# A change to a kernel

A Trainium2 kernel in Tile. Each change is traced through the code before it is run; then its result is given, and at the end why.

## The inputs

The reference program's inputs, by name, type and shape:

~~~text
x: float32 [3327, 256]
adj: float32 [3327, 3327]
L0_gnn_W1: float32 [64, 256]
L0_gnn_W2: float32 [64, 64]
L0_gnn_W3: float32 [64, 256]
L0_gnn_U1: float32 [2, 256, 256]
L0_gnn_U2: float32 [2, 256, 256]
L0_gnn_ln_g: float32 [256]
L0_gnn_ln_b: float32 [256]
L1_gnn_W_proj: float32 [256, 256]
L1_gnn_b_proj: float32 [256]
L1_gnn_W_gcn: float32 [256, 256]
L1_gnn_b_gcn: float32 [256]
L2_gnn_W: float32 [256, 256]
L2_gnn_a: float32 [512]
L3_gnn_W: float32 [256, 256]
L3_gnn_a: float32 [512, 1]
~~~

## The kernel

This version passes the check below. Parts that the changes do not touch are left out, as marked.

~~~python
import math
from contextlib import ExitStack
import concourse.bass as bass
import concourse.tile as tile
from concourse import bass_isa, mybir
from concourse.masks import make_identity
from concourse._compat import with_exitstack
F32 = mybir.dt.float32
BF16 = mybir.dt.bfloat16
I32 = mybir.dt.int32
U8 = mybir.dt.uint8
AF = mybir.ActivationFunctionType
ALU = mybir.AluOpType
AX = mybir.AxisListType
PSUM = bass.MemoryType.PSUM
DRAM = bass.MemoryType.DRAM
P = 128
N = 3327
NT = 26
NP = NT * P
LAST = N - (NT - 1) * P
D = 256
DA = 64
XW = D + 2
I8 = mybir.dt.int8
HB = NT // 2
QB = [range(0, 7), range(7, 14), range(14, 20), range(20, 26)]
SUB = 1664
ROUNDS = 5
JB = 4
FG = 3
ALPHA = 4.5
ALPHA_LAST = 5.5
ONE = 2.0**23
LOG = ONE / math.log(2)
HALF_CHUNKS = [(0, 512), (512, 512), (1024, 512), (1536, 128)]
LAST_ROWS = [(0, LAST - LAST % 16), (LAST - LAST % 16, LAST)]
EPS = 1e-5
TOP_P = 0.9
TOP_K = 700
NEG = -9000000000000000.0
SLOPE = 0.2
GROUP = 3
CHUNKS = [(c, min(512, NP - c)) for c in range(0, NP, 512)]
QUADS = [list(range(j, min(j + 4, NT))) for j in range(0, NT, 4)]
def rows_of(it):
    return P if it < NT - 1 else LAST
# ... lines 48 to 71 left out
):
    nc = tc.nc
    const = ctx.enter_context(tc.tile_pool(name="const", bufs=1))
    small = ctx.enter_context(tc.tile_pool(name="small", bufs=4))
    ps_bufs = {}
    dram = ctx.enter_context(tc.tile_pool(name="dram", bufs=1, space=DRAM))
    ident = const.tile([P, P], F32, name="ident")
    make_identity(nc, ident)
    def ps_big():
        return ps_bufs["pool"].tile([P, 512], F32, tag="big", bufs=ps_bufs["big"], name="ps_big")
    def ps_small():
        return ps_bufs["pool"].tile([P, 512], F32, tag="small", bufs=ps_bufs["small"], name="ps_small")
    def ps_out():
        return ps_bufs["pool"].tile([P, D], F32, tag="out", bufs=2, name="ps_out")
    def bcast_row(ap, n, name, pool):
        t = pool.tile([P, n], F32, name=name)
        nc.sync.dma_start(t, bass.AP(tensor=ap.tensor, offset=ap.offset, ap=[[0, P], [1, n]]))
        return t
    def load_kxn(ap, name, pool):
        t = pool.tile([P, 2, D], F32, name=name)
        nc.sync.dma_start(t, ap.rearrange("(c p) n -> p c n", p=P))
        return t
    def row_t(src, pool, tag, bufs):
        ps = ps_small()
        for c in range(2):
            nc.tensor.transpose(ps[:, c * P : (c + 1) * P], src[:, c * P : (c + 1) * P], ident)
        t = pool.tile([P, 2, P], F32, tag=tag, bufs=bufs, name=tag)
        nc.scalar.copy(t.rearrange("p c r -> p (c r)"), ps[:, :D])
        return t
    def stats_of(dst, src):
        st = small.tile([P, 6], F32, name="bn_st")
        nc.vector.bn_stats(st, src)
        nc.vector.bn_aggr(dst, st)
    def rstd_all(mv, pool, name):
        r = pool.tile([P, NT], F32, name=name)
        nc.vector.tensor_scalar(r, mv[:, :, 1], EPS, None, ALU.add)
        nc.scalar.activation(r, r, AF.Sqrt)
        nc.vector.reciprocal(r, r)
        return r
    def normed(dst, src, mv, rstd, it, relu):
        nc.vector.tensor_scalar(dst, src, mv[:, it, 0:1], rstd[:, it : it + 1], ALU.subtract, ALU.mult)
        if relu:
            nc.vector.tensor_scalar(dst, dst, 0.0, None, ALU.max)
    def weighted_rows(w, wt_pool, rhs, ps, engines):
        for n, quad in enumerate(QUADS):
# ... lines 117 to 119 left out
            wt = wt_pool.tile([P, 512], F32, tag="wt", bufs=3, name="wt")
# ... lines 121 to 129 left out
    def keep_ties(val, t, mthr_of, eq, cs, accum=None):
        nc.vector.tensor_scalar(eq, val, t, None, ALU.is_equal)
        mthr = mthr_of(val)
        nc.vector.tensor_tensor_scan(cs, eq, eq, 0.0, ALU.add, ALU.max)
        nc.vector.scalar_tensor_tensor(eq, cs, mthr, eq, ALU.is_lt, ALU.mult)
        nc.vector.scalar_tensor_tensor(val, eq, t, val, ALU.mult, ALU.add, accum_out=accum)
    zz_d = dram.tile([NP, D], F32, name="zz_d")
    xf_d = dram.tile([NP, D], F32, name="xf_d")
    def layer0_general(l0):
        wp = l0.enter_context(tc.tile_pool(name="l0w", bufs=1))
        xp = l0.enter_context(tc.tile_pool(name="l0x", bufs=2))
        pp = l0.enter_context(tc.tile_pool(name="l0p", bufs=4))
        ap_ = l0.enter_context(tc.tile_pool(name="l0adj", bufs=3))
        jp = l0.enter_context(tc.tile_pool(name="l0junk", bufs=1))
        tp = l0.enter_context(tc.tile_pool(name="l0t", bufs=2))
        sp = l0.enter_context(tc.tile_pool(name="l0s", bufs=2))
        w1s = wp.tile([P, 2, DA], F32, name="w1s")
        nc.sync.dma_start(w1s, w1t.rearrange("(c p) n -> p c n", p=P))
        w2s = wp.tile([DA, 2 * DA], F32, name="w2s")
        w3s = wp.tile([P, 2, 2 * DA], F32, name="w3s")
# ... lines 150 to 152 left out
        u1s = wp.tile([P, 2, 2, D], F32, name="u1s")
        u2s = wp.tile([P, 2, 2, D], F32, name="u2s")
# ... lines 155 to 157 left out
        rr = wp.tile([P, NT], F32, name="rr")
        kt = wp.tile([P, NP], F32, name="kt")
        def x_tile(name):
            return xp.tile([P, NT, XW], F32, tag="x", name=name)
# ... lines 162 to 166 left out
        mv = wp.tile([P, NT, 2], F32, name="mv0")
        for it in range(NT):
            stats_of(mv[:, it, :], h[:, it, :D])
        rstd = rstd_all(mv, wp, "rstd0")
        def keys_of(xt, s, it):
            ps = ps_small()
            for c in range(2):
                nc.tensor.matmul(ps[:, :P], w3s[:, c, :], xt[:, c, :], start=(c == 0), stop=(c == 1))
            b = s * DA
            nc.scalar.copy(kt[b : b + DA, it * P : (it + 1) * P], ps[b : b + DA, :P])
        for it in range(NT):
# ... lines 178 to 180 left out
        def neighbours(s, it, xf):
            acc = ps_bufs["pool"].tile([P, XW], F32, tag="acc", name="acc")
            w = XW if s == 0 else D
            for hb in range(2):
                blk = ap_.tile([P, HB, P], F32, tag="blk", name="blk")
# ... lines 186 to 195 left out
            row = tp.tile([P, D], F32, tag="xf_row", name="xf_row")
# ... lines 197 to 200 left out
        def probabilities(s, it, xa):
# ... lines 202 to 205 left out
            t1 = tp.tile([DA, P], F32, tag="t1", name="t1")
# ... lines 207 to 209 left out
            q = tp.tile([P, P], F32, tag="q", name="q")
            nc.scalar.copy(q, ps[:, :P])
            p = pp.tile([P, NP], F32, tag="p", name="p")
# ... lines 213 to 219 left out
            nmax = small.tile([P, 1], F32, name="nmax")
            nc.vector.tensor_reduce(nmax, p[:, :N], AX.X, ALU.max, negate=True)
            z = small.tile([P, 1], F32, name="z")
            nc.scalar.activation(p[:, :N], p[:, :N], AF.Exp, bias=nmax, accum_out=z)
            nc.gpsimd.memset(p[:, N:], 0.0)
            nc.vector.reciprocal(z, z)
            nc.vector.tensor_scalar(p, p, z, None, ALU.mult)
            return p
        def nucleus(ps_, on_act, between):
            g = len(ps_)
            t = sp.tile([P, GROUP], F32, tag="t", name="t")
            cand = sp.tile([P, GROUP], F32, tag="cand", name="cand")
            ncand = sp.tile([P, GROUP], F32, tag="ncand", name="ncand")
            f = sp.tile([P, GROUP], F32, tag="f", name="f")
            pm = sp.tile([P, GROUP], F32, tag="pm", name="pm")
            base = sp.tile([P, GROUP], F32, tag="base", name="base")
            ga = sp.tile([P, GROUP], F32, tag="ga", name="ga")
            sa = sp.tile([P, GROUP], F32, tag="sa", name="sa")
            nc.vector.memset(t, 2.0**-16)
            def mass(i):
                junk = jp.tile([P, NP], BF16, tag="junk_v", name="junk_v")
                nc.vector.scalar_tensor_tensor(
                    junk, ps_[i], cand[:, i : i + 1], ps_[i], ALU.is_ge, ALU.mult, accum_out=f[:, i : i + 1]
                )
            def mass_act(i):
                c = slice(i, i + 1)
                for func, acc in ((AF.Relu, ga), (AF.Sign, sa)):
                    junk = jp.tile([P, NP], BF16, tag="junk_a", name="junk_a")
                    nc.scalar.activation(junk, ps_[i], func, bias=ncand[:, c], accum_out=acc[:, c])
            def mass_act_end(i):
                c = slice(i, i + 1)
                nc.vector.tensor_scalar(sa[:, c], sa[:, c], float(NP), 0.5, ALU.add, ALU.mult)
                nc.vector.scalar_tensor_tensor(f[:, c], sa[:, c], cand[:, c], ga[:, c], ALU.mult, ALU.add)
            def take(c):
                nc.vector.scalar_tensor_tensor(
                    pm[:, c], f[:, c], TOP_P, cand[:, c], ALU.is_ge, ALU.mult
                )
                nc.vector.tensor_tensor(t[:, c], t[:, c], pm[:, c], ALU.max)
            everything = slice(0, g)
            for r in range(27):
# ... lines 260 to 287 left out
        def keep_nucleus(p, t):
            def ties(val):
                sgt = small.tile([P, 1], F32, name="sgt")
                nc.vector.scalar_tensor_tensor(val, val, t, val, ALU.is_gt, ALU.mult, accum_out=sgt)
                rt = small.tile([P, 1], F32, name="rt")
                nc.vector.reciprocal(rt, t)
                nc.vector.tensor_scalar(sgt, sgt, -1.0, TOP_P, ALU.mult, ALU.add)
                nc.vector.tensor_scalar(sgt, sgt, rt, 1.0, ALU.mult, ALU.add)
                return sgt
            total = small.tile([P, 1], F32, name="total")
            eq = jp.tile([P, NP], BF16, tag="eq", name="eq")
            cs = jp.tile([P, NP], F32, tag="cs", name="cs")
            keep_ties(p, t, ties, eq, cs, accum=total)
            nc.vector.tensor_scalar(total, total, 1e-12, None, ALU.max)
            nc.vector.reciprocal(total, total)
            return total
        xa, xf = h, h
        groups = [list(range(i, min(i + GROUP, NT))) for i in range(0, NT, GROUP)]
        for s in range(2):
            xa_next = x_tile("xa1") if s == 0 else None
# ... lines 308 to 310 left out
            for tiles in groups:
                ps_ = [probabilities(s, it, xa) for it in tiles]
                xft = {}
                def between(r):
                    if r % 9 == 4 and r // 9 < len(tiles):
                        it = tiles[r // 9]
                        xft[it] = neighbours(s, it, xf)
                on_act = [len(tiles) - 1] if len(tiles) > 1 else []
                t = nucleus(ps_, on_act, between)
                for i, it in enumerate(tiles):
                    if s == 0:
                        base = h[:, it, :D]
                    else:
                        base = tp.tile([P, D], F32, tag="base", name="base_row")
                        nc.sync.dma_start(base, zz_d[it * P : (it + 1) * P, :])
                    norm = keep_nucleus(ps_[i], t[:, i : i + 1])
                    po = ps_out()
                    weighted_rows(ps_[i], tp, xa, po, ["act"])
                    if s == 0:
                        row = xa_next[:, it, :D]
                    else:
                        row = tp.tile([P, D], F32, tag="xa_row", name="xa_row")
                    nc.scalar.mul(row, po, norm)
                    xt = row_t(row, tp, "xt", 2)
                    pz = ps_small()
                    for k, (lhs, u) in enumerate(((xft[it], u1s), (xt, u2s))):
                        for c in range(2):
                            nc.tensor.matmul(
                                pz[:, :D], lhs[:, c, :], u[:, s, c, :],
                                start=(k == 0 and c == 0), stop=(k == 1 and c == 1),
                            )
                    zrow = tp.tile([P, D], F32, tag="zrow", name="zrow")
                    nc.vector.tensor_tensor(zrow, pz[:, :D], base, ALU.add)
                    nc.sync.dma_start(zz_d[it * P : (it + 1) * P, :], zrow)
                    if s == 0:
                        keys_of(xt, 1, it)
            xa = xa_next
    left = const.tile([P, 2, 2, NT], F32, name="left")
    def layer0(l0):
        wp = l0.enter_context(tc.tile_pool(name="f0w", bufs=1))
        xp = l0.enter_context(tc.tile_pool(name="f0x", bufs=2))
        ep = l0.enter_context(tc.tile_pool(name="f0e", bufs=2 * FG))
        mp = l0.enter_context(tc.tile_pool(name="f0m", bufs=1))
        ap_ = l0.enter_context(tc.tile_pool(name="f0adj", bufs=3))
        tp = l0.enter_context(tc.tile_pool(name="f0t", bufs=2))
        sp = l0.enter_context(tc.tile_pool(name="f0s", bufs=3))
        psf = l0.enter_context(tc.tile_pool(name="psum_f", bufs=1, space=PSUM))
        def ps_wide():
            return psf.tile([P, 2 * 512], F32, tag="wide", bufs=2, name="ps_wide")
        def ps_rows():
            return psf.tile([P, 512], F32, tag="rows", bufs=2, name="ps_rows")
        def ps_row():
            return psf.tile([P, D], F32, tag="row", bufs=2, name="ps_row")
        def turned(src, tag, bufs):
            ps = ps_row()
            for c in range(2):
                nc.tensor.transpose(ps[:, c * P : (c + 1) * P], src[:, c * P : (c + 1) * P], ident)
            t = tp.tile([P, 2, P], F32, tag=tag, bufs=bufs, name=tag)
            nc.scalar.copy(t.rearrange("p c r -> p (c r)"), ps)
            return t
        q_d = dram.tile([2, NT, DA, P], F32, name="q_d")
        w1s = wp.tile([DA, D], F32, name="w1s")
        nc.sync.dma_start(w1s, w1)
        w2s = wp.tile([DA, DA], F32, name="w2s")
        nc.sync.dma_start(w2s, w2t)
        wkq = wp.tile([P, 2, 2, P], F32, name="wkq")
        for f in range(2):
            nc.sync.dma_start(
                wkq[:, f, :, f * DA : (f + 1) * DA], w3t.rearrange("(c p) n -> p c n", p=P)
            )
        for c in range(2):
            ps = ps_row()
            nc.tensor.matmul(ps[:, :DA], w1s[:, c * P : (c + 1) * P], w2s, start=True, stop=True)
            for f in range(2):
                nc.scalar.copy(wkq[:, f, c, (1 - f) * DA : (2 - f) * DA], ps[:, :DA])
        one8 = wp.tile([P, 8], F32, name="one8")
        nc.vector.memset(one8, 1.0)
        rr = wp.tile([P, NT], F32, name="rr")
        kt = wp.tile([P, 2, NP // 2], F32, name="kt")
        below = mp.tile([P, NP], F32, name="below")
        junk = mp.tile([P, NP], I8, name="junk_a")
        def x_tile(name):
            return xp.tile([P, NT, XW], F32, tag="x", name=name)
        def u_tiles(s):
            pair = []
            for u, name in ((u1t, "u1s"), (u2t, "u2s")):
                t = wp.tile([P, 2, D], F32, tag=name, name=name)
                nc.sync.dma_start(t, u[s].rearrange("(c p) n -> p c n", p=P))
                pair.append(t)
            return pair
# ... lines 401 to 406 left out
        mv = wp.tile([P, NT, 2], F32, name="mv0")
        for it in range(NT):
            stats_of(mv[:, it, :], h[:, it, :D])
        rstd = rstd_all(mv, wp, "rstd0")
        def keys_of(xt, s, it):
            ps = ps_row()
            f, i = divmod(it, HB)
            for c in range(2):
                nc.tensor.matmul(ps[:, :P], wkq[:, f, c, :], xt[:, c, :], start=(c == 0), stop=(c == 1))
            b, o = f * DA, (1 - f) * DA
            nc.scalar.copy(kt[b : b + DA, s, i * P : (i + 1) * P], ps[b : b + DA, :P])
            qs = tp.tile([P, P], F32, tag="qs", name="qs")
            nc.scalar.copy(qs[o : o + DA, :], ps[o : o + DA, :P])
            nc.sync.dma_start(q_d[s, it], qs[o : o + DA, :])
        for it in range(NT):
# ... lines 422 to 424 left out
        def neighbours(s, it, xf):
            acc = ps_rows()
            w = XW if s == 0 else D
            for chunks in QB:
                n = len(chunks)
                blk = ap_.tile([P, 7, P], F32, tag="blk", name="blk")
# ... lines 431 to 440 left out
            row = tp.tile([P, D], F32, tag="xf_row", name="xf_row")
# ... lines 442 to 445 left out
        def group(s, tiles, xa, xf, xa_next, us):
            g = len(tiles)
            es, xft = [], {}
            def sm(name, n=1):
                return sp.tile([P, n, FG], F32, tag=name, name=name)
            z, nm = sm("z"), sm("nm")
            for i, it in enumerate(tiles):
                q = tp.tile([P, P], F32, tag="q", name="q")
                for f in range(2):
                    nc.sync.dma_start(q[f * DA : (f + 1) * DA, :], q_d[s, it])
                e = ep.tile([P, NP], F32, tag="e", name="e")
                mx = sp.tile([P, 5], F32, tag="mx", name="mx")
                for n, (c0, cw) in enumerate(HALF_CHUNKS):
                    pl = ps_wide()
                    for f in range(2):
                        nc.tensor.matmul(
                            pl[:, f * 512 : f * 512 + cw], q[f * DA : (f + 1) * DA, :],
                            kt[f * DA : (f + 1) * DA, s, c0 : c0 + cw], start=True, stop=True,
                        )
                    parts = [(slice(0, 2), cw, n)] if cw == 512 else [(0, cw, n), (1, cw - 1, n + 1)]
                    for f, w, k in parts:
                        nc.vector.tensor_scalar(
                            e.rearrange("p (f c) -> p f c", f=2)[:, f, c0 : c0 + w],
                            pl.rearrange("p (f c) -> p f c", f=2)[:, f, :w],
                            1.0, None, ALU.mult, ALU.max, accum_out=mx[:, k : k + 1],
                        )
                nc.vector.tensor_reduce(nm[:, 0, i : i + 1], mx, AX.X, ALU.max, negate=True)
                nc.scalar.activation(
                    e[:, :N], e[:, :N], AF.Exp, bias=nm[:, 0, i : i + 1], accum_out=z[:, 0, i : i + 1]
                )
                nc.gpsimd.memset(e[:, N:], 0.0)
                es.append(e)
                yield
            G = slice(0, g)
            Z = z[:, 0, G]
            lz, T, rz, u0, k, gr = sm("lz"), sm("T"), sm("rz"), sm("u0"), sm("k"), sm("gr")
            tc_ = sm("tc")
            v = sm("v", 4)
            x2, l1 = sm("x2", 4), sm("l1", 4)
            bq = sm("bq")
            nc.vector.tensor_scalar(T[:, 0, G], Z, TOP_P, None, ALU.mult)
            nc.vector.tensor_tensor(tc_[:, 0, G], Z, T[:, 0, G], ALU.subtract)
            for n in (0, 2):
                nc.vector.tensor_scalar(v[:, n, G], Z, TOP_P - 3e-5, None, ALU.mult)
            nc.vector.reciprocal(rz[:, 0, G], Z)
            nc.vector.tensor_scalar(lz[:, 0, G], Z.bitcast(I32), 1.0 / LOG, -127 / LOG * ONE - math.log(N), ALU.mult, ALU.add)
            nc.vector.tensor_scalar(k[:, 0, G], lz[:, 0, G], -0.25768432, 0.34, ALU.mult, ALU.max)
            nc.vector.tensor_scalar(k[:, 0, G], k[:, 0, G], -0.19, None, ALU.add)
            nc.vector.reciprocal(gr[:, 0, G], k[:, 0, G])
            nc.vector.scalar_tensor_tensor(gr[:, 0, G], gr[:, 0, G], 0.09, Z, ALU.mult, ALU.mult)
            nc.vector.tensor_scalar(u0[:, 0, G], lz[:, 0, G], 0.13432043, 1.83757898, ALU.mult, ALU.add)
            nc.vector.tensor_tensor(u0[:, 0, G], u0[:, 0, G], lz[:, 0, G], ALU.mult)
            c_bits = v[:, 3, G].bitcast(I32)
            nc.vector.tensor_scalar(
                c_bits, u0[:, 0, G], LOG, 127 * ONE + 0.54330429 * LOG, ALU.mult, ALU.add
            )
            for i in range(g):
                nc.vector.scalar_tensor_tensor(
                    below[:, :SUB], es[i][:, :SUB], v[:, 3, i : i + 1], es[i][:, :SUB],
                    ALU.is_lt, ALU.mult, accum_out=bq[:, 0, i : i + 1],
                )
            nc.vector.scalar_tensor_tensor(x2[:, 0, G], bq[:, 0, G], N / SUB, rz[:, 0, G], ALU.mult, ALU.mult)
            nc.vector.scalar_tensor_tensor(x2[:, 1, G], v[:, 3, G], ALPHA, rz[:, 0, G], ALU.mult, ALU.mult)
            nc.vector.tensor_scalar(x2[:, 1, G], x2[:, 1, G], 1.0 - TOP_P, None, ALU.add)
            nc.vector.tensor_scalar(x2[:, 0:2, G], x2[:, 0:2, G], 1e-3, 0.8, ALU.max, ALU.min)
            nc.vector.tensor_scalar(x2[:, 2:4, G], x2[:, 0:2, G], -1.0, 1.0, ALU.mult, ALU.add)
            nc.vector.tensor_copy(l1[:, :, G], x2[:, :, G].bitcast(I32))
            nc.vector.tensor_tensor(l1[:, 0:2, G], l1[:, 2:4, G], l1[:, 0:2, G], ALU.subtract)
            nc.vector.tensor_tensor(l1[:, 0, G], l1[:, 0, G], l1[:, 1, G], ALU.subtract)
            nc.vector.tensor_tensor(l1[:, 0, G], l1[:, 0, G], k[:, 0, G], ALU.mult)
            nc.vector.tensor_scalar(l1[:, 0, G], l1[:, 0, G], -1.5 * LOG, 1.5 * LOG, ALU.max, ALU.min)
            nc.vector.tensor_tensor(c_bits, c_bits, l1[:, 0, G], ALU.add)
            nc.vector.scalar_tensor_tensor(v[:, 3, G], T[:, 0, G], 1.0, v[:, 3, G], ALU.is_le, ALU.add)
            yield
            st = sm("st", 4)
            m, d = sm("m", 2), sm("d", 2)
            a1, a2, ncand, ga, sa = sm("a1"), sm("a2"), sm("ncand"), sm("ga"), sm("sa")
            for r in range(ROUNDS):
                on_act = list(range(g - 1 - r % 2, g)) if g > 1 else []
                A = slice(on_act[0], g) if on_act else None
                if on_act:
                    nc.vector.tensor_scalar(ncand[:, 0, A], v[:, 3, A], -1.0, None, ALU.mult)
                for i in on_act:
                    c = slice(i, i + 1)
                    nc.scalar.activation(junk, es[i], AF.Relu, bias=ncand[:, 0, c], accum_out=ga[:, 0, c])
                    nc.scalar.activation(junk, es[i], AF.Sign, bias=ncand[:, 0, c], accum_out=sa[:, 0, c])
                for i in range(g):
                    if i not in on_act:
                        nc.vector.scalar_tensor_tensor(
                            below, es[i], v[:, 3, i : i + 1], es[i], ALU.is_ge, ALU.mult,
                            accum_out=v[:, 1, i : i + 1],
                        )
                if on_act:
                    nc.vector.scalar_tensor_tensor(sa[:, 0, A], sa[:, 0, A], float(NP), v[:, 3, A], ALU.add, ALU.mult)
                    nc.vector.scalar_tensor_tensor(v[:, 1, A], sa[:, 0, A], 0.5, ga[:, 0, A], ALU.mult, ALU.add)
                if r == 0:
                    nc.vector.memset(st[:, 1, G], 0.0)
                    nc.vector.memset(st[:, 3, G], 3.0)
                    nc.vector.tensor_tensor(st[:, 0, G], v[:, 1, G], gr[:, 0, G], ALU.add)
                    nc.vector.reciprocal(a1[:, 0, G], v[:, 3, G])
                    nc.vector.scalar_tensor_tensor(a1[:, 0, G], a1[:, 0, G], -3.0, gr[:, 0, G], ALU.mult, ALU.mult)
                    nc.vector.tensor_tensor(st[:, 2, G], st[:, 0, G], a1[:, 0, G], ALU.add)
                nc.vector.tensor_tensor(m[:, :, G], v[:, 1:3, G], v[:, 0:2, G], ALU.is_ge)
                four = [P, 2, 2, g]
                nc.vector.copy_predicated(
                    st.rearrange("p (n w) i -> p n w i", n=2)[:, :, :, G],
                    m[:, :, G].bitcast(I32).unsqueeze(2).to_broadcast(four),
                    v[:, 1::2, G].unsqueeze(1).to_broadcast(four),
                )
                nc.vector.tensor_tensor(d[:, :, G], st[:, 2:4, G], st[:, 0:2, G], ALU.subtract)
                al = ALPHA if r < ROUNDS - 1 else ALPHA_LAST
                nc.vector.scalar_tensor_tensor(a1[:, 0, G], v[:, 3, G], -al, T[:, 0, G], ALU.mult, ALU.add)
                nc.vector.scalar_tensor_tensor(a1[:, 0, G], a1[:, 0, G], 0.0, st[:, 0, G], ALU.max, ALU.subtract)
                nc.vector.reciprocal(a2[:, 0, G], d[:, 0, G])
                nc.vector.tensor_tensor(a1[:, 0, G], a1[:, 0, G], a2[:, 0, G], ALU.mult)
                nc.vector.scalar_tensor_tensor(a1[:, 0, G], a1[:, 0, G], 1.0, d[:, 1, G], ALU.min, ALU.mult)
                nc.vector.tensor_tensor(v[:, 3, G], st[:, 1, G], a1[:, 0, G], ALU.add)
                if r % 2 == 0 and r // 2 < g:
                    it = tiles[r // 2]
                    xft[it] = neighbours(s, it, xf)
                yield
            for i, it in enumerate(tiles):
                e = es[i]
                c = slice(i, i + 1)
                w9 = sp.tile([P, 9], F32, tag="w9", name="w9")
                run8 = sp.tile([P, 8], F32, tag="run8", name="run8")
                kept8 = sp.tile([P, 8], F32, tag="kept8", name="kept8")
                bel, tot = sm("bel"), sm("tot")
                short = left[:, s, 0, it : it + 1]
                nc.vector.memset(w9[:, 0:1], 0.0)
                nc.vector.scalar_tensor_tensor(
                    below, e, v[:, 3, c], e, ALU.is_lt, ALU.mult, accum_out=bel[:, 0, c]
                )
                nc.vector.max(w9[:, 1:9], below)
                nc.vector.tensor_tensor(short, tc_[:, 0, c], bel[:, 0, c], ALU.subtract)
                nc.vector.tensor_tensor_scan(run8, one8, w9[:, 0:8], short, ALU.mult, ALU.add)
                nc.vector.tensor_tensor(left[:, s, 1, it : it + 1], run8[:, 7:8], w9[:, 8:9], ALU.add)
                nc.vector.scalar_tensor_tensor(
                    kept8, run8, 0.0, w9[:, 1:9], ALU.is_lt, ALU.mult, accum_out=tot[:, 0, c]
                )
                nc.vector.match_replace(below, kept8, below, 0.0)
                nc.vector.tensor_tensor(e, e, below, ALU.subtract)
                nc.vector.scalar_tensor_tensor(tot[:, 0, c], tot[:, 0, c], T[:, 0, c], short, ALU.add, ALU.add)
                nc.vector.tensor_scalar(tot[:, 0, c], tot[:, 0, c], 1e-12, None, ALU.max)
                nc.vector.reciprocal(tot[:, 0, c], tot[:, 0, c])
                yield
                if s == 0:
                    base = h[:, it, :D]
                else:
                    base = tp.tile([P, D], F32, tag="base", bufs=1, name="base_row")
                    nc.sync.dma_start(base, zz_d[it * P : (it + 1) * P, :])
                po = ps_rows()[:, :D]
                for j0 in range(0, NT, 8):
                    m = min(8, NT - j0)
                    pt = ps_wide()
                    for k in range(m):
                        jc = j0 + k
                        nc.tensor.transpose(pt[:, k * P : (k + 1) * P], e[:, jc * P : (jc + 1) * P], ident)
                    wt = tp.tile([P, 8 * P], F32, tag="wt", name="wt")
                    nc.scalar.copy(wt[:, : m * P], pt[:, : m * P])
                    for k in range(m):
                        jc = j0 + k
                        nc.tensor.matmul(
                            po, wt[:, k * P : (k + 1) * P], xa[:, jc, :D], start=(jc == 0), stop=(jc == NT - 1)
                        )
                if s == 0:
                    row = xa_next[:, it, :D]
                else:
                    row = tp.tile([P, D], F32, tag="xa_row", bufs=1, name="xa_row")
                nc.scalar.mul(row, po, tot[:, 0, c])
                xt = turned(row, "xt", 2)
                pz = ps_row()
                for n, (lhs, u) in enumerate(((xft[it], us[0]), (xt, us[1]))):
                    for cc in range(2):
                        nc.tensor.matmul(
                            pz[:, :D], lhs[:, cc, :], u[:, cc, :],
                            start=(n == 0 and cc == 0), stop=(n == 1 and cc == 1),
                        )
                zrow = tp.tile([P, D], F32, tag="zrow", bufs=1, name="zrow")
                nc.vector.tensor_tensor(zrow, pz[:, :D], base, ALU.add)
                nc.sync.dma_start(zz_d[it * P : (it + 1) * P, :], zrow)
                if s == 0:
                    keys_of(xt, 1, it)
        def overlapped(makers, apart):
            running, tick = [], 0
            makers = list(makers)
            while makers or running:
                if makers and tick % apart == 0:
                    running.append(makers.pop(0)())
                for gen in list(running):
                    try:
                        next(gen)
                    except StopIteration:
                        running.remove(gen)
                tick += 1
        groups = [list(range(i, min(i + FG, NT))) for i in range(0, NT, FG)]
        xa, xf = h, h
        for s in range(2):
            xa_next = x_tile("xa1") if s == 0 else None
            if s == 1:
                xf = x_tile("xf1")
                nc.sync.dma_start(xf[:, :, :D], xf_d.rearrange("(t p) d -> p t d", p=P))
            us = u_tiles(s)
            overlapped(
                [lambda t=t: group(s, t, xa, xf, xa_next, us) for t in groups], 7
            )
            xa = xa_next
    with ExitStack() as l0:
        layer0(l0)
    bad = small.tile([P, 2, NT], F32, name="bad")
    some = small.tile([P, 1], F32, name="some")
    nc.vector.tensor_scalar(bad, left[:, :, 0, :], 0.0, None, ALU.is_lt)
    bad2 = small.tile([P, 2, NT], F32, name="bad2")
    nc.vector.tensor_scalar(bad2, left[:, :, 1, :], 0.0, None, ALU.is_ge)
    nc.vector.tensor_tensor(bad, bad, bad2, ALU.mult)
    nc.vector.tensor_scalar(bad, bad, -1.0, 1.0, ALU.mult, ALU.add)
    valid = small.tile([P, 1], F32, name="valid")
    nc.vector.tensor_scalar(valid, ident[:, LAST : LAST + 1], -1.0, 1.0, ALU.mult, ALU.add)
    nc.vector.tensor_scalar(bad[:, :, NT - 1], bad[:, :, NT - 1], valid, None, ALU.mult)
    nc.vector.tensor_reduce(some, bad, AX.XY, ALU.max)
    some_all = small.tile([P, 1], F32, name="some_all")
    nc.gpsimd.partition_all_reduce(some_all, some, P, bass_isa.ReduceOp.max)
    some_i = small.tile([P, 1], I32, name="some_i")
    nc.vector.tensor_copy(some_i, some_all)
    some_r = nc.values_load(some_i[0:1, 0:1], min_val=0, max_val=1)
    with tc.If(some_r > 0):
        with ExitStack() as l0:
            ps_bufs.update(pool=l0.enter_context(tc.tile_pool(name="psum_b", bufs=1, space=PSUM)), big=3, small=2)
            layer0_general(l0)
    psum = ctx.enter_context(tc.tile_pool(name="psum_g", bufs=1, space=PSUM))
    ps_bufs.update(pool=psum, big=2, small=2)
    res = ctx.enter_context(tc.tile_pool(name="res", bufs=1))
    work = ctx.enter_context(tc.tile_pool(name="work", bufs=2))
    def ps_acc(k):
        return psum.tile([P, D + 1], F32, tag=f"acc{k % 4}", name=f"ps_acc{k % 4}")
    def resident(tag):
        return res.tile([P, NT, D], F32, tag=tag, name=tag)
    wps = load_kxn(w_proj, "wps", res)
    wgs = load_kxn(w_gcn, "wgs", res)
    g_b = bcast_row(ln_g, D, "g_b", res)
    b_b = bcast_row(ln_b, D, "b_b", res)
    bp = res.tile([P, 2], F32, name="bp")
    nc.sync.dma_start(bp, b_proj.rearrange("(c p) -> p c", p=P))
    bg = bcast_row(b_gcn, D, "bg", res)
    pos_d = dram.tile([NT, P, NP], U8, name="pos_d")
    def weights_of(w, a, name):
        t = res.tile([P, 2, D + 2], F32, name=name)
        nc.sync.dma_start(t[:, :, :D], w.rearrange("(c p) n -> p c n", p=P))
        ab = work.tile([P, 2 * D], F32, tag="ab", bufs=1, name="ab")
        nc.sync.dma_start(ab, bass.AP(tensor=a.tensor, offset=a.offset, ap=[[0, P], [1, 2 * D]]))
        for c in range(2):
            for k in range(2):
                junk = work.tile([P, D], F32, tag="junk_w", bufs=1, name="junk_w")
                nc.vector.scalar_tensor_tensor(
                    junk, t[:, c, :D], 1.0, ab[:, k * D : (k + 1) * D], ALU.mult, ALU.mult,
                    accum_out=t[:, c, D + k : D + k + 1],
                )
        return t
    w2l = weights_of(w_l2, a_l2, "w2l")
    w3l = weights_of(w_l3, a_l3, "w3l")
    spans = [list(range(i, min(i + 4, NT))) for i in range(0, NT, 4)]
    def rstd_of(mv, name, n):
        r = work.tile([P, 4], F32, tag=name, name=name)
        nc.vector.tensor_scalar(r[:, :n], mv[:, :n, 1], EPS, None, ALU.add)
        nc.scalar.activation(r[:, :n], r[:, :n], AF.Sqrt)
        nc.vector.reciprocal(r[:, :n], r[:, :n])
        return r
    def normed_t(src, mv, rstd, k):
        hr = work.tile([P, D], F32, tag="hr", name="hr")
        nc.vector.tensor_scalar(hr, src, mv[:, k, 0:1], rstd[:, k : k + 1], ALU.subtract, ALU.mult)
        ps = ps_small()
        for c in range(2):
            nc.tensor.transpose(ps[:, c * P : (c + 1) * P], hr[:, c * P : (c + 1) * P], ident)
        t = work.tile([P, 2, P], F32, tag="ht", name="ht")
        nc.scalar.activation(t.rearrange("p c r -> p (c r)"), ps[:, :D], AF.Relu)
        return t
    def stats_tile(name):
        return work.tile([P, 4, 2], F32, tag=name, name=name)
# ... lines 724 to 726 left out
    gw = res.tile([P, NT, D + 1], F32, tag="rhs", bufs=1, name="gw")
    for span in spans:
        a, b = span[0], span[-1] + 1
        nc.sync.dma_start(hz[:, a:b, :], zz_d[a * P : b * P, :].rearrange("(t p) d -> p t d", p=P))
        full = min(b, NT - 1)
        if full > a:
            nc.sync.dma_start(xs[:, a:full, :], x[a * P : full * P].rearrange("(t p) d -> p t d", p=P))
# ... lines 734 to 736 left out
    for span in spans:
        n = len(span)
        mv = stats_tile("mv_z")
        for k, it in enumerate(span):
# ... lines 741 to 743 left out
        for k, it in enumerate(span):
# ... lines 745 to 750 left out
        for k, it in enumerate(span):
# ... lines 752 to 759 left out
            h2 = work.tile([P, 2, P], F32, tag="h2", name="h2")
# ... lines 761 to 767 left out
    counts = res.tile([P, NT], F32, name="counts")
    def feat_into(it, po):
        pre = work.tile([P, D], F32, tag="pre", name="pre")
        nc.vector.tensor_tensor(pre, po, bg, ALU.add)
        nc.vector.scalar_tensor_tensor(xn[:, it, :], pre, 0.0, xs[:, it, :], ALU.max, ALU.add)
    def load_adj_rows(pool, it, **kw):
        t = pool.tile([P, NP], F32, tag="adj", name="adj_rows", **kw)
        r = rows_of(it)
        if r < P:
            nc.vector.memset(t, 0.0)
        for r0, r1 in LAST_ROWS if r < P else [(0, P)]:
            nc.sync.dma_start(t[r0:r1, :N], adj[it * P + r0 : it * P + r1, :])
        return t
    with tc.tile_pool(name="l1", bufs=2) as l1:
        for it in range(NT):
            po = ps_acc(it)
            for hb in range(2):
                blk = l1.tile([P, HB * P], F32, tag="blk", bufs=3, name="blk")
# ... lines 786 to 788 left out
                filt = l1.tile([P, HB * P], F32, tag="filt", name="filt")
                nc.vector.scalar_tensor_tensor(filt, blk, 0.0, blk, ALU.max, ALU.mult)
                nc.scalar.activation(filt, filt, AF.Tanh)
                for j in range(HB):
# ... lines 793 to 798 left out
            pos = l1.tile([P, NP], U8, tag="pos", name="pos")
            nc.vector.tensor_scalar(
                pos[:, :N], ar[:, :N], 0.0, None, ALU.is_gt, ALU.add, accum_out=counts[:, it : it + 1]
            )
            nc.gpsimd.memset(pos[:, N:], 0)
            nc.sync.dma_start(pos_d[it], pos)
            feat_into(it, po[:, :D])
    most = small.tile([P, 1], F32, name="most")
    nc.vector.tensor_reduce(most, counts, AX.X, ALU.max)
    most_all = small.tile([P, 1], F32, name="most_all")
    nc.gpsimd.partition_all_reduce(most_all, most, P, bass_isa.ReduceOp.max)
    most_i = small.tile([P, 1], I32, name="most_i")
    nc.vector.tensor_copy(most_i, most_all)
    most_r = nc.values_load(most_i[0:1, 0:1], min_val=0, max_val=NP)
    with tc.If(most_r > TOP_K):
        with tc.tile_pool(name="l1g", bufs=2) as lg, tc.tile_pool(name="l1g1", bufs=1) as lg1:
            for it in range(NT):
                ar = load_adj_rows(lg, it)
                fl = lg1.tile([P, NP], F32, tag="fl", name="fl")
# ... lines 818 to 823 left out
                t = small.tile([P, 1], F32, name="tk_t")
                cand = small.tile([P, 1], F32, name="tk_cand")
                cnt = small.tile([P, 1], F32, name="tk_cnt")
                base = small.tile([P, 1], F32, name="tk_base")
                junk = lg1.tile([P, NP], BF16, tag="junk", name="junk")
                nc.vector.memset(t, 2.0**-126)
                for r in range(30):
                    if r < 7:
                        nc.vector.tensor_scalar(cand, t, 2.0 ** (64 >> r), None, ALU.mult)
                    else:
# ... lines 834 to 837 left out
                        )
                    nc.vector.tensor_scalar(junk, fl, cand, None, ALU.is_ge, ALU.add, accum_out=cnt)
                    nc.vector.scalar_tensor_tensor(cnt, cnt, float(TOP_K), cand, ALU.is_ge, ALU.mult)
                    nc.vector.tensor_tensor(t, t, cnt, ALU.max)
                def ties(val):
                    above = small.tile([P, 1], F32, name="above")
                    nc.vector.tensor_scalar(junk, val, t, None, ALU.is_gt, ALU.add, accum_out=above)
                    nc.vector.scalar_tensor_tensor(val, val, t, val, ALU.is_gt, ALU.mult)
                    nc.vector.tensor_scalar(above, above, -1.0, TOP_K + 1.0, ALU.mult, ALU.add)
                    return above
                eq = lg1.tile([P, NP], BF16, tag="eq", name="eq")
                cs = lg1.tile([P, NP], F32, tag="cs", name="cs")
# ... lines 850 to 853 left out
    def attention(xin, w, eye, finish):
        wh = res.tile([P, NT, D + 1], F32, tag="rhs", bufs=1, name="wh")
        nc.gpsimd.memset(wh[:, :, D:], 1.0)
        sd = res.tile([P, NT, 2], F32, tag="sd", name="sd")
# ... lines 858 to 871 left out
        with tc.tile_pool(name="att", bufs=2) as at, tc.tile_pool(name="att1", bufs=1) as at1:
            dk = at1.tile([P, NP], F32, name="dk")
# ... lines 874 to 880 left out
            low = at1.tile([P, 1], F32, name="low")
            nc.vector.tensor_reduce(low, dk[:, :N], AX.X, ALU.min)
            nc.vector.tensor_scalar(low, low, -1.0, None, ALU.add)
            nc.vector.tensor_scalar(dk[:, :N], dk[:, :N], low, None, ALU.subtract)
            d2 = at1.tile([P, NT], F32, name="d2")
            nc.vector.tensor_scalar(d2, sd[:, :, 1], SLOPE, None, ALU.mult)
            if not eye:
                part = at1.tile([P, D], F32, name="part")
# ... lines 889 to 892 left out
                ones = at1.tile([P, P], F32, name="ones")
# ... lines 894 to 896 left out
                whsum = at1.tile([P, D], F32, name="whsum")
                nc.scalar.copy(whsum, ps[:, :D])
            def rows_ahead(span):
                n = len(span)
                top = at.tile([P, 4], F32, tag="top", name="top")
                for k, it in enumerate(span):
                    pos = at.tile([P, NP], U8, tag="pos", name="pos_rows")
                    nc.sync.dma_start(pos, pos_d[it])
                    junk = at.tile([P, NP], BF16, tag="junk", bufs=1, name="junk")
                    nc.vector.tensor_tensor_reduce(
                        junk[:, :N], pos[:, :N], dk[:, :N], 1.0, 0.0, ALU.mult, ALU.max,
                        accum_out=top[:, k : k + 1],
                    )
                nc.vector.tensor_scalar(top[:, :n], top[:, :n], low, None, ALU.add)
                s, d = (sd[:, span[0] : span[-1] + 1, q] for q in range(2))
                if eye:
                    nc.vector.tensor_tensor(top[:, :n], top[:, :n], d, ALU.max)
                nc.vector.tensor_tensor(top[:, :n], top[:, :n], s, ALU.add)
                nc.vector.scalar_tensor_tensor(
                    top[:, :n], top[:, :n], SLOPE, top[:, :n], ALU.mult, ALU.max
                )
                nc.vector.tensor_scalar(top[:, :n], top[:, :n], 0.7, None, ALU.add)
                col = at.tile([P, 2, 4], F32, tag="col", name="col")
                nc.vector.tensor_tensor(col[:, 0, :n], s, top[:, :n], ALU.subtract)
                nc.vector.scalar_tensor_tensor(col[:, 1, :n], s, SLOPE, top[:, :n], ALU.mult, ALU.subtract)
                out_ = at.tile([P, 2, 4 * P], F32, tag="sb", name="sb")
                for q in range(2):
# ... lines 924 to 931 left out
            for i, span in enumerate(spans):
# ... lines 933 to 936 left out
                for j0 in range(0, NT, JB):
                    nj = min(JB, NT - j0)
                    blk = at.tile([P, 4, JB, P], F32, tag="blk", bufs=3, name="blk_a")
                    nc.sync.dma_start(
# ... lines 941 to 943 left out
                    for j in range(nj):
                        jc = j0 + j
                        if eye and jc in span:
                            k = jc - span[0]
                            nc.vector.tensor_tensor(blk[:, k, j, :], blk[:, k, j, :], ident, ALU.max)
                        e1 = at.tile([P, 4 * P], F32, tag="e1", bufs=3, name="e1")
                        e2 = at.tile([P, 4 * P], F32, tag="e2", bufs=3, name="e2")
                        nc.scalar.activation(e1[:, :m], sb[:, 0, :m], AF.Exp, bias=sd[:, jc, 1:2])
                        nc.scalar.activation(e2[:, :m], sb[:, 1, :m], AF.Exp, bias=d2[:, jc : jc + 1])
                        nc.vector.tensor_tensor(e1[:, :m], e1[:, :m], e2[:, :m], ALU.max)
                        e1v = e1.rearrange("p (t i) -> p t i", t=4)[:, :n, :]
                        nc.vector.scalar_tensor_tensor(
                            e1v, blk[:, :n, j, :], 0.0, e1v, ALU.is_gt, ALU.min
                        )
                        for k in range(n):
# ... lines 959 to 964 left out
                for k, it in enumerate(span):
                    po = pos_[k]
                    den = work.tile([P, 1], F32, tag="den", name="den")
# ... lines 968 to 970 left out
                    else:
                        none = work.tile([P, 1], F32, tag="none", name="none")
                        nc.vector.tensor_scalar(none, po[:, D : D + 1], 0.0, None, ALU.is_equal)
                        nc.vector.scalar_tensor_tensor(
                            den, none, float(N), po[:, D : D + 1], ALU.mult, ALU.add
                        )
                        nc.vector.reciprocal(den, den)
                        acc = work.tile([P, D], F32, tag="accs", name="accs")
# ... lines 979 to 981 left out
    def finish2(it, po, rden):
        nc.vector.scalar_tensor_tensor(xs[:, it, :], po, rden, xn[:, it, :], ALU.mult, ALU.add)
    attention(xn, w2l, True, finish2)
    def finish3(it, po, rden):
        v = work.tile([P, D], F32, tag="v", name="v")
        nc.vector.tensor_scalar(v, po, rden, None, ALU.mult)
        e = work.tile([P, D], F32, tag="ev", name="ev")
        nc.vector.tensor_scalar(e, v, 0.0, None, ALU.min)
        nc.scalar.activation(e, e, AF.Exp)
        nc.vector.scalar_tensor_tensor(v, v, 0.0, e, ALU.max, ALU.add)
        o = work.tile([P, D], F32, tag="o", name="o")
        nc.vector.scalar_tensor_tensor(o, v, -1.0, xs[:, it, :], ALU.add, ALU.add)
        for r0, r1 in LAST_ROWS if it == NT - 1 else [(0, P)]:
            nc.sync.dma_start(out[it * P + r0 : it * P + r1, :], o[r0:r1, :])
# ... lines 996 to 999 left out
):
# ... lines 1001 to 1030 left out
    for name, a in arrays.items():
        a = np.ascontiguousarray(a)
        ins[f"in_{name}"] = a
        aps.append(nc.dram_tensor(f"in_{name}", a.shape, mybir.dt.from_np(a.dtype), kind="ExternalInput").ap())
    aps.append(nc.dram_tensor("out_x", (N, D), F32, kind="ExternalOutput").ap())
# ... lines 1036 to 1039 left out
~~~

## The check

Each version is built for the chip and then run in the instruction-level simulator with its race detector on. The run must end, and the outputs must be finite and agree with the reference within bounds. A version can fail by a data race, a semaphore race, a deadlock, NaN or inf, wrong values, a read of memory that it has not written, or a refusal by the build. The simulator fills memory that was never written with NaN and refuses most reads of bytes that still belong to an earlier tile. Tile gives a tile its slot at its first write; tiles of one tag take their slots in the order in which the code first writes them, while other ready work may be reordered; a deadlock over slots is found when the kernel is built. The race detector takes semaphore waits and drains, with what follows from them, as order. Queue order serves between TensorE's matmuls and transposes, except in the row-tile case below; on another engine it does not order a compute instruction's write after an earlier compute instruction's read, whatever the distance. It also counts as data races, when nothing orders them, two engines on one PSUM bank and 32-partition quadrant, reads included; two matmuls from different row tiles of one tiling mode into one bank and quadrant; and two Pool instructions in which different Q7 cores both read or both write the same 16 partitions, the cores being counted from each operand's start partition. A wait on an engine's compute instruction covers its earlier compute instructions. Most reads of SBUF or PSUM bytes last written under another tensor's name are refused, padding included.

## Change 1, to the kernel above

~~~diff
--- before.py
+++ after.py
@@ -345,7 +345,7 @@
                     if s == 0:
                         keys_of(xt, 1, it)
             xa = xa_next
-    left = const.tile([P, 2, 2, NT], F32, name="left")
+    left = const.tile([P, 2, 4, NT], F32, name="left")
     def layer0(l0):
         wp = l0.enter_context(tc.tile_pool(name="f0w", bufs=1))
         xp = l0.enter_context(tc.tile_pool(name="f0x", bufs=2))
@@ -485,8 +485,8 @@
             bq = sm("bq")
             nc.vector.tensor_scalar(T[:, 0, G], Z, TOP_P, None, ALU.mult)
             nc.vector.tensor_tensor(tc_[:, 0, G], Z, T[:, 0, G], ALU.subtract)
-            for n in (0, 2):
-                nc.vector.tensor_scalar(v[:, n, G], Z, TOP_P - 3e-5, None, ALU.mult)
+            for n, below_p in ((0, 3e-5), (2, 3.1e-5)):
+                nc.vector.tensor_scalar(v[:, n, G], Z, TOP_P - below_p, None, ALU.mult)
             nc.vector.reciprocal(rz[:, 0, G], Z)
             nc.vector.tensor_scalar(lz[:, 0, G], Z.bitcast(I32), 1.0 / LOG, -127 / LOG * ONE - math.log(N), ALU.mult, ALU.add)
             nc.vector.tensor_scalar(k[:, 0, G], lz[:, 0, G], -0.25768432, 0.34, ALU.mult, ALU.max)
@@ -570,6 +570,7 @@
                 w9 = sp.tile([P, 9], F32, tag="w9", name="w9")
                 run8 = sp.tile([P, 8], F32, tag="run8", name="run8")
                 kept8 = sp.tile([P, 8], F32, tag="kept8", name="kept8")
+                least = sp.tile([P, 1], F32, name="least")
                 bel, tot = sm("bel"), sm("tot")
                 short = left[:, s, 0, it : it + 1]
                 nc.vector.memset(w9[:, 0:1], 0.0)
@@ -583,10 +584,16 @@
                 nc.vector.scalar_tensor_tensor(
                     kept8, run8, 0.0, w9[:, 1:9], ALU.is_lt, ALU.mult, accum_out=tot[:, 0, c]
                 )
-                nc.vector.match_replace(below, kept8, below, 0.0)
-                nc.vector.tensor_tensor(e, e, below, ALU.subtract)
+                nc.vector.scalar_tensor_tensor(kept8, kept8, 0.0, kept8, ALU.is_equal, ALU.max)
+                nc.vector.tensor_reduce(least, kept8, AX.X, ALU.min)
+                nc.vector.scalar_tensor_tensor(
+                    e, e, least, e, ALU.is_ge, ALU.mult, accum_out=left[:, s, 3, it : it + 1]
+                )
                 nc.vector.scalar_tensor_tensor(tot[:, 0, c], tot[:, 0, c], T[:, 0, c], short, ALU.add, ALU.add)
-                nc.vector.tensor_scalar(tot[:, 0, c], tot[:, 0, c], 1e-12, None, ALU.max)
+                nc.vector.scalar_tensor_tensor(
+                    left[:, s, 2, it : it + 1], least, 0.5, tot[:, 0, c], ALU.mult, ALU.add
+                )
+                nc.vector.tensor_scalar(tot[:, 0, c], left[:, s, 3, it : it + 1], 1e-12, None, ALU.max)
                 nc.vector.reciprocal(tot[:, 0, c], tot[:, 0, c])
                 yield
                 if s == 0:
@@ -657,6 +664,8 @@
     nc.vector.tensor_scalar(bad, left[:, :, 0, :], 0.0, None, ALU.is_lt)
     bad2 = small.tile([P, 2, NT], F32, name="bad2")
     nc.vector.tensor_scalar(bad2, left[:, :, 1, :], 0.0, None, ALU.is_ge)
+    nc.vector.tensor_tensor(bad, bad, bad2, ALU.mult)
+    nc.vector.tensor_tensor(bad2, left[:, :, 3, :], left[:, :, 2, :], ALU.is_lt)
     nc.vector.tensor_tensor(bad, bad, bad2, ALU.mult)
     nc.vector.tensor_scalar(bad, bad, -1.0, 1.0, ALU.mult, ALU.add)
     valid = small.tile([P, 1], F32, name="valid")
~~~

### Trace

1. The diff, hunk by hunk.
 - `left` grows from `[P, 2, 2, NT]` to `[P, 2, 4, NT]`, in `const`.
 - In `group`, `v[:, 0, G]` keeps `TOP_P - 3e-5`, and `v[:, 2, G]` becomes `TOP_P - 3.1e-5`.
 - A new tile `least`, `[P, 1]` F32, comes from `sp` (3 bufs) under its own tag.
 - `match_replace` and `e - below` go. In their place come a patch of `kept8`, a min reduce into `least`, and a masked in-place write of `e` with its sum in `left[:, s, 3, it]`.
 - `left[:, s, 2, it]` gets `0.5 * least + tot`, and `tot` is rebuilt from index 3.
 - In the final test, `bad` is also multiplied by `left3 < left2`.

2. Space. `left` goes from 416 to 832 bytes per partition. `least` adds three 32-byte slots, 96 bytes, so growth is about 512 bytes.
 Large items while `layer0` is open: `x` 2 x 26832 = 53664, `e` 6 x 13312 = 79872, `below` 13312, `junk` 3328, `kt` 13312, `blk` 3 x 3584 = 10752. Together they are 174240.
 Weights: 1024 + 256 + 2048 + 4096 and about 512 of small columns, 7936, giving 182176. The printed `f0t` tags: `q` 1024, `qs` 1024, `base` 1024, `wt` 8192, `xa_row` 1024, `xt` 2048, `zrow` 1024, `xf_row` 2048, which is 17408, giving 199584. `f0s` is about 3 KB, and `const` with `small` a few KB.
 The buffer count of the turned `xf` tile is in the left-out lines of `neighbours`, so the total cannot be formed against about 208 KiB. It is not far below, and this risk stays open at a size of 512 bytes.

3. Indices of `left`. Rows 2 and 3 of dimension 2 are written at `[:, s, 2, it : it + 1]` and `[:, s, 3, it : it + 1]`. First trip s=0, it=0; middle s=0, it=13 (group [12, 13, 14]); last s=1, it=25 (group [24, 25]). `groups` covers 0..25 for both s, so all 2 x 26 columns of both rows are written before `left[:, :, 3, :]` is read. The read is `[P, 2, 26]`, the shape of `bad2`. No unwritten byte is read.

4. Does a bracket end lose its update? `m = v[:, 1:3] >= v[:, 0:2]`: m0 is f >= v0, m1 is v2 >= f. Formerly v0 = v2, so f exactly equal set both. `st[0]` and `st[2]` then became equal, d was 0, and `reciprocal(a2)` had a zero input. Now v2 lies about 1.1e-6 relative under v0, several fp32 ulps, so both bits can never be set together.
 The new case is f in (v2, v0), where neither bit is set. `st` was initialised whole in round 0: rows 1 and 3 by memset, 0 and 2 by arithmetic. It therefore holds the previous bracket and d is as before. `v[:, 3]` is recomputed from that bracket and stays near the same point. There f is about 3.05e-5 Z under T, so `short` is slightly negative, which the top-8 step can generally finish. A row that misses is caught by `left0 < 0` or `left1 >= 0` and goes to `layer0_general`. The cost is possible extra work, not wrong data.

5. Is `least` the smallest kept value? `w9[:, 1:9]` holds the eight largest of `below`, descending. `run8[0] = short + 0` and `run8[k] = short + w9[1] + ... + w9[k]`, nondecreasing. `kept8` is therefore a prefix followed by zeros. Example: short = -0.02, values 0.009, 0.008, 0.007, 0.006: run8 = -0.02, -0.011, -0.003, +0.004. Kept are 0.009, 0.008, 0.007. The patch `(kept8 == 0) max kept8` turns zeros into 1.0, and the min is 0.007. Then `e >= 0.007` keeps those three and everything at or above the threshold, since those exceed every value of `below`. This is the set that the old subtraction kept.

6. Suspicion: with nothing kept, `least` becomes 1.0 and only the maximum survives. Nothing is kept when run8[0] = short >= 0, or when the kept values themselves are zero. The first makes `left[:, :, 0, :] < 0` false, so `bad` becomes 1 and the general path rewrites `zz_d`. In the second, short < 0 and all eight are zero, so run8[7] + w9[8] = short < 0, and `left1 >= 0` fails, with the same result. All values stay finite meanwhile: the sum is clamped at 1e-12 before `reciprocal`.

7. Ties at `least`. The old match replaced only the counted entries; the new mask keeps every tied one. `tot` before its clamp is kept + T + (Z - T - bel), the intended mass. One extra tie adds a whole `least`, above the margin of half, so `left3 < left2` fails and the fallback runs. Without ties the two sums differ by fp32 rounding, small beside half a `least` for a spread softmax. Should rounding exceed it, the test either sends the row to the fallback, which costs no correctness, or lets through a tie of negligible mass.

8. Order of uses of `tot`: its accumulator output comes first, then the add of T and `short`, then the read into `left2`, and only then the overwrite from `left3`. The old chain divided by the intended mass; the new one divides by the real sum of `e`, the same but for rounding. `kept8` is patched only after its sum is taken.

9. Legality and hazards. All new instructions are VectorE on SBUF fp32 from partition 0, so the two SBUF inputs share a start quadrant and the held-instruction hang in the Trainium skill's VectorE page has no A. Its warning that DRAIN does not make a same-engine read-after-write safe applies to `least`, read as a scalar right after its reduce. That is a tracked tile dependency, and Tile emits the wait. The in-place `e` write has equal patterns for input and output. Transposes of `e` read it afterwards through the same tracking.

10. Slots. `least` is written and last read before the next `yield`, in the order of `w9` and `run8`, so three slots cannot form a cycle. Removing `match_replace` leaves `below` read only by `max`, and its next writer is ordered after that by tracking.

11. Final test. `bad` is multiplied by `bad2`, then `bad2` is rewritten with the third condition and multiplied again, both tracked. The complement comes after, and row 127 of tile 25 is cleared by `valid`. For that padding row finite sums suffice.

12. Weighing. The riskiest new access is the mask with `least` when nothing is kept, closed by the `left0` and `left1` tests that send the tile set to `layer0_general`. What remains is the space total with its hidden term, and rounding. The forecast is that the version passes.

Verdict before the run: it passes the check (chance of passing: 85 in 100).

### Result

The version passed the check. It also gave the right result on a Trainium2 chip.

## Why change 1 passed

A near version produced NaN or inf:

~~~text
NonfiniteError: a2_6504 has 1 nonfinite elements, 0.26041666666666663%
~~~

From that version to this one:

~~~diff
--- before.py
+++ after.py
@@ -486,6 +486,6 @@
             nc.vector.tensor_scalar(T[:, 0, G], Z, TOP_P, None, ALU.mult)
             nc.vector.tensor_tensor(tc_[:, 0, G], Z, T[:, 0, G], ALU.subtract)
-            for n in (0, 2):
-                nc.vector.tensor_scalar(v[:, n, G], Z, TOP_P - 3e-5, None, ALU.mult)
+            for n, below_p in ((0, 3e-5), (2, 3.1e-5)):
+                nc.vector.tensor_scalar(v[:, n, G], Z, TOP_P - below_p, None, ALU.mult)
             nc.vector.reciprocal(rz[:, 0, G], Z)
             nc.vector.tensor_scalar(lz[:, 0, G], Z.bitcast(I32), 1.0 / LOG, -127 / LOG * ONE - math.log(N), ALU.mult, ALU.add)
~~~

The easiest place to break is `nc.vector.reciprocal(a2[:, 0, G], d[:, 0, G])`. The mask line compares `v[:, 1:3, G]` with `v[:, 0:2, G]`, so the first bit means f >= v0 and the second means v2 >= f.

In the near version `for n in (0, 2)` made v0 and v2 the same bits. A mass f equal to that bound set both bits, `copy_predicated` put the same pair into both ends of `st`, and both rows of `d` became 0. The reciprocal of 0 is inf. The message fits: `a2` is `[P, 1, FG]`, 128 x 3 = 384 elements, and 1/384 is the printed 0.2604%.

With `((0, 3e-5), (2, 3.1e-5))` v2 lies 1e-6 Z under v0, about 1.1e-6 relative and several fp32 steps. No f meets both tests, so an upper end taken from f stays strictly above a lower one. An f in the gap sets neither bit and leaves the previous bracket whole.

The deciding rule comes from the code and the message. The original kernel has the same equal bounds, and no line protected it: its data did not hit equality. Likely the new `e` and `tot` moved the low bits of the second pass. The near version's behaviour on a chip is not run.

The trace in hindsight. The forecast was right. Step 4 decided it: it read both mask bits, found the zero `d` behind `reciprocal(a2)` under equal bounds, and showed that the split excludes it. Step 12 named the mask with `least` as the riskiest access, although the near version's run puts the danger at the bounds. The result settles the space doubt of step 2, whose total lacked a buffer count in left-out lines of `neighbours`. Step 7's remark that a tie let through by rounding would be negligible was an estimate; the run shows only that outputs stayed within bounds.

To carry over. When a bracket is updated by two inclusive comparisons and then divided by its width, check whether one value can satisfy both. A pass on given data does not show that equality cannot occur, and any change that shifts low bits can expose it.
